# A change to a kernel

A Trainium2 kernel in raw Bass. Each change is traced through the code before it is run; then its result is given, and at the end why.

## The inputs

From the reference program:

~~~python
kernel_name = 'mk_metaformer_d4_conv_nhwc128_r4_e77193'
~~~

The reference program's inputs, by name, type and shape:

~~~text
x: float32 [2, 32, 32, 32]
L0_conv_in_proj_w: float32 [128, 32]
L0_conv_conv_w: float32 [64, 1, 3, 3]
L0_conv_conv_b: float32 [64]
L0_conv_x_proj_w: float32 [4, 40, 64]
L0_conv_dt_projs_w: float32 [4, 64, 8]
L0_conv_dt_projs_b: float32 [4, 64]
L0_conv_A_logs: float32 [256, 16]
L0_conv_Ds: float32 [256]
L0_conv_ln_w: float32 [64]
L0_conv_ln_b: float32 [64]
L0_conv_out_proj_w: float32 [32, 64]
L0_ffn_W: float32 [32, 32]
L0_ffn_V: float32 [32, 32]
L0_ffn_gamma: float32 [32]
L0_ffn_beta: float32 [32]
L1_conv_W: float32 [3, 3, 32, 32]
L1_conv_beta: float32 [3]
L1_conv_v: float32 [3]
L1_conv_bias: float32 [3]
L1_ffn_gate_w: float32 [16, 32]
L1_ffn_gate_b: float32 [16]
L1_ffn_weight1: float32 [16, 33, 128]
L1_ffn_weight2: float32 [16, 129, 32]
L2_conv_coefs: float32 [32, 32, 15]
L2_conv_bias: float32 [1, 1, 1, 32]
L2_conv_diag_bias: float32 [1, 1, 1, 32]
L2_ffn_W: float32 [32, 32]
L2_ffn_V: float32 [32, 32]
L2_ffn_gamma: float32 [32]
L2_ffn_beta: float32 [32]
L3_conv_Wq: float32 [32, 32]
L3_conv_Wk: float32 [32, 32]
L3_conv_Wv: float32 [32, 32]
L3_conv_pos1: float32 [1, 1, 2, 64, 64]
L3_conv_pos2: float32 [1, 1, 2, 16, 16]
L3_conv_pos3: float32 [1, 1, 2, 256, 256]
L3_conv_pos4: float32 [1, 1, 2, 4, 4]
L3_conv_Wo: float32 [32, 32]
L3_conv_bo: float32 [32]
L3_ffn_gate_w: float32 [16, 32]
L3_ffn_gate_b: float32 [16]
L3_ffn_weight1: float32 [16, 33, 128]
L3_ffn_weight2: float32 [16, 129, 32]
~~~

## The kernel

This version passes the check below. Parts that the changes do not touch are left out, as marked.

~~~python
import itertools
import numpy as np
import concourse.bass as bass
from concourse import mybir
from contextlib import ExitStack
F32 = mybir.dt.float32
BF16 = mybir.dt.bfloat16
I32 = mybir.dt.int32
ACT = mybir.ActivationFunctionType
ALU = mybir.AluOpType
AX_X = mybir.AxisListType.X
NB, SIDE, C = 2, 32, 32
T = SIDE * SIDE
R = NB * C
D = 64
NS = 16
WIN = 8
NW = (SIDE // WIN) ** 2
POS = WIN * WIN
L = NB * POS
RANK = 8
BANK = 512
E, HID, TOPK = 16, 128, 8
MARK = -3e38
NLEV = 5
# ... lines 26 to 43 left out
def build_program(nc, io):
    with ExitStack() as ctx:
        sig = Signals(nc, ctx)
        chain_n = {"dve": 0, "act": 0, "pool": 0}
        def sb(name, shape, dt=F32, stack=ctx):
            return stack.enter_context(nc.sbuf_tensor(name, shape, dt))
# ... lines 50 to 57 left out
        ident = sb("ident", [128, 128])
# ... lines 59 to 63 left out
        xn = xn_one[0:R]
        xn_tok = sb("xn_tok", [128, T // 128, R])
# ... lines 66 to 69 left out
        def keep_streaming(pe, dump, n):
            for _ in range(n):
                pe.matmul(dump, stream[:, 0:128], stream[:], start=True, stop=True)
# ... lines 73 to 141 left out
            def wait_out(self, eng, h=1):
                eng.wait_ge(sig["ln_out"], 2 * self.k + h + 1)
            def wait_tokens(self, eng):
                eng.wait_ge(sig["ln_scaled"], 2 * self.k + 2)
        with ExitStack() as st:
# ... lines 147 to 166 left out
            with ExitStack() as s2:
# ... lines 168 to 177 left out
                acc = sb("acc", [128, SIDE // 2, SIDE], stack=s2)
                pick_f = y_l[0:96, 0:2].rearrange("p k w d -> p (k w d)").rearrange("p (n m) -> p n m", n=NS)
                with ExitStack() as s3:
                    p_a = ps("p_a", [128, T], stack=s3)
# ... lines 182 to 185 left out
                    norm = Norm(p_a, p_b, eps6, x_tok)
# ... lines 187 to 191 left out
                    with nc.Block() as block:
                        @block.sync
                        def _(sp):
# ... lines 195 to 199 left out
                            for t, n in ((w_bc, "w_bc"), (xw, "xw"), (dtw, "dtw"), (b_dt, "b_dt"), (perm, "perm"),
                                         (skip, "skip"), (pick_f, "pick"), (w_out, "w_out"),
                                         (ln_w, "ln_w"), (ln_b, "ln_b"), (unperm, "unperm")):
                                sp.dma_start(t[:] if t is not pick_f else t, io[n]).then_inc(sig["load_scan"], 16)
                            sp.wait_ge(sig["load_scan"], 16 * 11)
# ... lines 205 to 219 left out
                        def _(pe):
# ... lines 221 to 232 left out
                            for h in range(2):
                                c = slice(h * BANK, (h + 1) * BANK)
                                norm.wait_out(pe, h)
                                pe.matmul(p_v[:, c], w_in[:, 0], xn[:, c], start=True, stop=True).then_inc(sig["xv"], 1)
# ... lines 237 to 247 left out
                        def _(dve):
# ... lines 249 to 258 left out
                            dve.scalar_tensor_tensor(acc[:], tap_rows(8, MID, MID), w_conv[:, 8:9], acc[:], ALU.mult, ALU.add).then_inc(sig["conv_lower"], 1)
# ... lines 260 to 288 left out
                with ExitStack() as s3:
                    p_t = ps("p_t", [L, NW * D], stack=s3)
                    p_w = ps("p_w", [128, 128], stack=s3)
                    p_s = ps("p_s", [128, 4, BANK], stack=s3)
                    NPAIR = NW // 2
                    with nc.Block() as block:
# ... lines 295 to 305 left out
                        def _(pe):
                            for w in range(NW):
                                for b in range(NB):
                                    rows = slice(b * D, (b + 1) * D)
# ... lines 310 to 331 left out
                        def _(dve):
# ... lines 333 to 336 left out
                            for back in range(2):
                                rows = slice(back * D, (back + 1) * D)
# ... lines 339 to 344 left out
                        def _(act):
                            act.activation(ln_one[:, 0:1], ln_one[:, 0:1], ACT.Ln, bias=1.0)
                            act.activation(ln_one[:, 1:2], ln_one[:, 1:2], ACT.Exp).then_inc(sig["ln_one"], 1)
                            for i in range(1, NPAIR, 2):
                                act.wait_ge(sig["seq_made"], i + 1)
                                copy_seq(i, act.copy).then_inc(sig["seq_copied_odd"], 1)
                with ExitStack() as s3:
# ... lines 352 to 362 left out
                    with nc.Block() as block:
# ... lines 364 to 377 left out
                        def _(act):
                            act.wait_ge(sig["ln_one"], 1)
                            for i in range(NCH):
                                k, c = cols(i)
                                act.wait_ge(sig["step_made"], i + 1)
                                act.activation(ex[:, k, c], p_d[:, i % 4], ACT.Abs, bias=b_dt[:, k:k + 1]).then_inc(sig["abs"], 1)
                                act.activation(above[:, k, c], p_d[:, i % 4], ACT.Relu, bias=b_dt[:, k:k + 1]).then_inc(sig["step_read"], 1)
                                act.wait_ge(sig["abs"], i + 1)
                                act.activation(ex[:, k, c], ex[:, k, c], ACT.Exp, scale=-1.0).then_inc(sig["exp_neg"], 1)
# ... lines 387 to 390 left out
                            for i in range(NCH):
                                k, c = cols(i)
                                act.activation(step[:, k, c], ex[:, k, c], ACT.Ln, bias=1.0).then_inc(sig["log1"], 1)
# ... lines 394 to 427 left out
                        def _(sp):
                            for i, s in enumerate(("part_hi", "part_mid", "part_lo")):
                                sp.wait_ge(sig[s], 4)
                                for k in range(2):
                                    for dst, row in ((b_parts, 0), (c_parts, 32)):
                                        sp.dma_start(dst[32 * i:32 * i + 32, k], part[i][k * R + row:k * R + row + 32]).then_inc(sig["parts_stacked"], 16)
                            sp.wait_ge(sig["parts_stacked"], 192)
            with ExitStack() as s2:
                UC = NW * L // 2
# ... lines 437 to 452 left out
                p_o = p_bb[:, 1]
# ... lines 454 to 473 left out
                with nc.Block() as block:
                    @block.tensor
                    def _(pe):
# ... lines 477 to 541 left out
                        for h in range(2):
                            pe.wait_ge(sig["y_normed"], h + 1)
                            for w in range(HW8 * h, HW8 * (h + 1)):
                                for b in range(NB):
                                    rows = slice(b * POS, (b + 1) * POS)
# ... lines 547 to 556 left out
                    def _(act):
                        def read_y(g):
                            act.wait_ge(sig["y_summed"], (g + 1) * NS)
                            act.copy(group_out(g, 0, HW8), group_in(0, HW8)).then_inc(sig["y_read"], 1)
                        def decays(u):
# ... lines 562 to 566 left out
                            src = step[:, k, c0:c0 + UC].rearrange("p (w l) -> p w l", l=L)
# ... lines 568 to 571 left out
                            act.activation(dst[:, :, 1:L], src[:, :, 1:L], ACT.Exp, scale=decay[:, k, n:n + 1]).then_inc(sig["d_a"], 1)
# ... lines 573 to 598 left out
                        def roots(h):
                            w = slice(HW8 * h, HW8 * (h + 1))
                            act.wait_ge(sig["y_sqsum"], h + 1)
                            act.activation(stat[:, 2, w], stat[:, 1, w], ACT.Sqrt, bias=eps5[:, 0:1], scale=1.0 / D).then_inc(sig["y_sd"], 1)
                        def scale_shift(h):
                            act.wait_ge(sig["y_turned"], h + 1)
                            for wy in (2 * h, 2 * h + 1):
                                src = p_img[:, 4 * wy * POS:(4 * wy + 4) * POS].rearrange("p (w y x) -> p y w x", w=4, y=WIN)
                                dst = y_img[:, WIN * wy:WIN * wy + WIN].rearrange("p y (w x) -> p y w x", w=4)
                                act.activation(dst, src, ACT.Identity, bias=ln_b[:, 0:1], scale=ln_w[:, 0:1]).then_inc(sig["y_scaled"], 1)
                        squares(0)
                        roots(0)
                        for i, w in enumerate((0, 4)):
                            act.wait_ge(sig["y_last"], i + 1)
                            act.copy(group_out(3, w, 4), group_in(w, 4)).then_inc(sig["y_last_read"], 1)
# ... lines 614 to 618 left out
                    def _(dve):
# ... lines 620 to 636 left out
                        half = lambda h: slice(HW8 * h, HW8 * (h + 1))
                        spread = lambda n, w: stat[:, n, w].rearrange("p (w a) -> p w a", a=1).broadcast_to([L, HW8, D])
                        def centre(h, src):
# ... lines 640 to 642 left out
                            dve.tensor_tensor(y_tok[:, w], src, spread(0, w), ALU.subtract).then_inc(sig["y_centred"], 1)
                        def normalise(h):
                            w = half(h)
                            dve.wait_ge(sig["y_squared"], h + 1)
                            dve.tensor_reduce(stat[:, 1, w], y_sq[:, w], AX_X, ALU.add).then_inc(sig["y_sqsum"], 1)
# ... lines 648 to 690 left out
def more(nc, io, loc):
    ctx, sig, sb, ps, chain, unchain, Norm = (loc[k] for k in ("ctx", "sig", "sb", "ps", "chain", "unchain", "Norm"))
    keep_streaming, stream = loc["keep_streaming"], loc["stream"]
    x, xn, ident, eps5, eps6, ones64, xn_tok = (loc[k] for k in ("x", "xn", "ident", "eps5", "eps6", "ones64", "xn_tok"))
    xn_one = loc["xn_one"]
    ln_sq = loc["ln_sq"]
    def halves():
        return [(h, slice(h * BANK, (h + 1) * BANK)) for h in range(2)]
    def recurrent(tag, swept, use, beside):
# ... lines 700 to 702 left out
        with ExitStack() as st:
# ... lines 704 to 711 left out
            with ExitStack() as s2:
                p_a = ps(tag + "p_a", [128, T], stack=s2)
# ... lines 714 to 717 left out
                norm = Norm(p_a, p_b, eps5)
                with nc.Block() as block:
                    @block.sync
                    def _(sp):
                        for t, src in ((w, io[tag + "_W"]), (v, io[tag + "_V"]), (gb, io[tag + "_gb"])):
                            sp.dma_start(t[:], src).then_inc(s("load"), 16)
                        beside.load(sp)
                        sp.wait_ge(*at("load", 48))
                    @block.tensor
                    def _(pe):
# ... lines 728 to 731 left out
                        norm.wait_out(pe, 1)
                        for h, c in halves():
                            for b in range(NB):
                                rows = slice(b * C, (b + 1) * C)
# ... lines 736 to 747 left out
                    def _(dve):
# ... lines 749 to 757 left out
                        dve.wait_ge(*at("sd", 1))
# ... lines 759 to 768 left out
                    def _(act):
                        norm.act(act)
                        act.wait_ge(*at("stats", 1))
                        act.activation(mv[hi, 4:5], mv[hi, 1:2], ACT.Sqrt, bias=eps5[hi, 0:1]).then_inc(s("sd"), 1)
# ... lines 773 to 780 left out
            with ExitStack() as s2:
                p_z = ps(tag + "p_z", [128, 2, BANK], stack=s2)
                if not swept:
# ... lines 784 to 787 left out
                    with nc.Block() as block:
                        @block.tensor
                        def _(pe):
# ... lines 791 to 806 left out
                            ns, columns = next(others)
                            for t in range(T):
# ... lines 809 to 814 left out
                                if t == BULK + 5:
                                    assert not columns
                                    others = itertools.chain(others, front.pe_bulk(pe))
                                    ns, columns = next(others, (0, 0))
                                if t > HALF + 4 and columns and goes(ns, columns):
                                    beats.append((ns, columns + 8))
                                    ns, columns = next(others, (0, 0))
                                    continue
                                if t > HALF + 4 and not columns:
                                    ns, columns = next(others, (0, 0))
# ... lines 825 to 845 left out
                else:
# ... lines 847 to 863 left out
                    with nc.Block() as block:
# ... lines 865 to 908 left out
                        def _(dve):
# ... lines 910 to 918 left out
                            dve.tensor_reduce(count[:], differ[:].rearrange("p n b -> p (n b)"), AX_X, ALU.max).then_inc(s("differ"), 1)
# ... lines 920 to 925 left out
            with nc.Block() as block:
# ... lines 927 to 935 left out
                def _(act):
                    act.activation(xn[C:R], by_batch[0:C, 1:T + 1, 1], ACT.Copy).then_inc(s("moved"), 1)
    with ExitStack() as st:
# ... lines 939 to 954 left out
        class Filter:
            def load(self, sp):
                sp.dma_start(wf[:], io["bin_w"]).then_inc(sig["load_bin"], 16)
                sp.dma_start(sc[:], io["bin_s"]).then_inc(sig["load_bin"], 16)
# ... lines 959 to 964 left out
            def dve_spread(self, dve, link, p):
                dve.wait_ge(sig["load_bin"], 32)
                dve.tensor_reduce(sm[:, 0:1], wf[:], AX_X, ALU.add).then_inc(sig["w_sum"], 1)
# ... lines 968 to 971 left out
            def act_root(self, act, p):
                act.wait_ge(sig["w_sqtotal"], 1)
                act.activation(sm[:, 3:4], p[0:R, T - 1:T], ACT.Sqrt, scale=1.0 / N_ALL).then_inc(sig["w_sd"], 1)
# ... lines 975 to 980 left out
            def dve_solve(self, dve, link, p):
# ... lines 982 to 997 left out
                for k in range(NLEV):
# ... lines 999 to 1001 left out
                    rows = row[:].rearrange("p (a b) -> p a b", a=1).broadcast_to([R, NLEV, NLEV + 1])
# ... lines 1003 to 1022 left out
        p_a = ps("b1p_a", [128, T], stack=st)
        p_b = ps("b1p_b", [128, T], stack=st)
        p_c = ps("b1p_c", [128, 2, BANK], stack=st)
        PART = BANK // 2
        norm = Norm(p_a, p_b, eps6)
# ... lines 1028 to 1030 left out
        with nc.Block() as block:
# ... lines 1032 to 1035 left out
            def _(pe):
                norm.pe(pe, 11)
                norm.wait_out(pe)
# ... lines 1039 to 1050 left out
            def _(act):
# ... lines 1052 to 1056 left out
                act.copy(further, inner).then_inc(sig["acts_further"], 1)
            @block.vector
            def _(dve):
                link = chain(dve, "dve")
                norm.dve(dve)
                norm.wait_out(dve)
                for n in range(NACT):
                    dve.tensor_scalar(sg[:, n], xn[:], shift(n), -0.5, ALU.add, ALU.add).then_inc(sig["act_in"], 1)
# ... lines 1065 to 1080 left out
    def experts(tag, use):
# ... lines 1082 to 1084 left out
        G = NB * E
        NTG = T // 128
        with ExitStack() as st:
# ... lines 1088 to 1106 left out
            p_a = ps(tag + "p_a", [128, T], stack=st)
# ... lines 1108 to 1110 left out
            norm = Norm(p_a, p_b, eps5)
            p_l = p_l2[0:G].rearrange("p h n -> p (h n)")
            p_m = p_a[0:G]
            p_pool, p_e, p_r = p_a[0:R, 0:G], p_b[0:C, BANK:BANK + G], p_a[0:G, BANK:BANK + C]
            p_x = [p_l2[h * R:(h + 1) * R, h] for h in range(2)]
            PER = NTG // 2
            with nc.Block() as block:
                @block.sync
                def _(sp):
                    for t, n in ((gate, tag + "_gate"), (w1, tag + "_w1"), (w2, tag + "_w2"), (b2, tag + "_b2"), (own, "own")):
                        sp.dma_start(t[:], io[n]).then_inc(s("load"), 16)
                    sp.dma_start(pooled[3 * C:], io["own_one"]).then_inc(s("load"), 16)
                    sp.wait_ge(*at("load", 96))
# ... lines 1124 to 1127 left out
                def _(pe):
# ... lines 1129 to 1131 left out
                    for h, c in halves():
                        norm.wait_out(pe, h)
# ... lines 1134 to 1160 left out
                    pe.transpose(p_r, outs[:].rearrange("p b e -> p (b e)"), ident[0:C, 0:C]).then_inc(s("out_turned"), 1)
# ... lines 1162 to 1172 left out
                def _(act):
# ... lines 1174 to 1177 left out
                    act.activation(pr[:], p_m, ACT.Exp, bias=small[:, 0:1], accum_out=small[:, 1:2]).then_inc(s("exp"), 1)
# ... lines 1179 to 1181 left out
                    take_pooled(1, act.copy)
# ... lines 1183 to 1185 left out
                def _(dve):
                    link = chain(dve, "dve")
                    norm.dve(dve)
                    for h, c in halves():
# ... lines 1190 to 1196 left out
                    pick_out(slice(0, BANK))
                    link(dve.reciprocal(small[:, 2:3], small[:, 1:2]))
                    dve.tensor_scalar(shares[:], ident[0:G, 0:G], small[:, 2:3], None, ALU.mult).then_inc(s("weights"), 1)
                    pick_out(slice(BANK, T)).then_inc(s("weights"), 1)
# ... lines 1201 to 1205 left out
                    take_pooled(0, dve.tensor_copy)
                    dve.wait_ge(*at("expert_out", 1))
                    dve.wait_ge(*at("load", 96))
                    dve.tensor_tensor(outs[:], p_e.rearrange("p (e b) -> p b e", b=NB),
                                      b2[:].rearrange("p (a e) -> p a e", a=1).broadcast_to([C, NB, E]), ALU.add).then_inc(s("biased"), 1)
                    dve.wait_ge(*at("out_turned", 1))
                    for b in range(NB):
                        ins = dve.tensor_scalar(outb[:, b], p_r, own[:, b:b + 1], small[:, 2:3], ALU.mult, ALU.mult)
                    ins.then_inc(s("outb"), 1)
                    for h, c in halves():
                        dve.wait_ge(*at("spread", h + 1))
# ... lines 1217 to 1301 stand in the diff
        HEADS = 2
        HC = C // 4 // HEADS
        JC = NB * HEADS * HC
        NJ = NB * HEADS
        KEYS = 256
        W1, W3 = (SIDE // 8) ** 2, (SIDE // 16) ** 2
        WITHIN = {2: 0, 0: 1}
        aq = sb("aq", [128, 2, 128], stack=st)
        ak = sb("ak", [128, 2, 128], stack=st)
        aqk = sb("aqk", [128, 2, 128], stack=st)
        E3C = NB * 3 * HEADS * HC
# ... lines 1313 to 1328 left out
        vv = sb("vv", [128, 2, NTG, NJ, 32], stack=st)
# ... lines 1330 to 1332 left out
        scored = sb("scored", [128, EARLY, NJ, KEYS], stack=st)
        weights = sb("weights", [128, EARLY, 2, BANK], stack=st)
        nmx = sb("anmx", [128, NU, NJ, 2], stack=st)
# ... lines 1336 to 1369 left out
        def entries(u):
            g, t = units[u]
            for j in range(NJ):
                for n in range(1 if g == 2 else 2):
                    c = slice(0, KEYS) if g == 2 else slice(n * 128, (n + 1) * 128)
                    bias = pos3[:, t % 2, j % 2] if g == 2 else pos1[:, j % 2]
                    yield j, n, c, bias
        def score(pe, dst, u, j, n=0):
            g, t = units[u]
            rows = slice(32 * j, 32 * j + 32)
# ... lines 1380 to 1384 left out
        def score_half(pe, dst, u, j, n):
            t = units[u][1]
            rows = slice(32 * j, 32 * j + 32)
            k0 = t // 2 * KEYS + n * 128
            return pe.matmul(dst[:, n * 128:(n + 1) * 128], q[rows, 0, t * 128:(t + 1) * 128], xo[rows, 0, k0:k0 + 128], start=True, stop=True)
        def biased(dve, banks, u):
            last = 0 if units[u][0] == 2 else 1
            for j, n, c, bias in entries(u):
                if n == 0:
                    dve.wait_ge(sig["at_scores"], NJ * u + j + 1)
                ins = dve.tensor_tensor_reduce(scored[:, u % EARLY, j, c], banks[j][:, c], bias, 1.0, 3e38, ALU.add, ALU.min, nmx[:, u, j, n:n + 1])
                if n == last:
                    ins.then_inc(sig["at_max"], 1)
        def shifted(dve, u):
            dve.wait_ge(sig["at_max"], NJ * (u + 1))
# ... lines 1400 to 1411 left out
        class Front:
            @staticmethod
            def load(sp):
                loads = [(aq, "at_q"), (ak, "at_k"), (av, "at_v"), (ae1, "at_e1"), (ae3, "at_e3"), (pos1, "pos1"), (pos2, "pos2"),
                         (pos3, "pos3"), (pos4, "pos4"), (abo, "at_bo"), (ao, "at_o"), (aow, "at_ow"), (centre, "centre"), (spread_var, "spread_var")]
                for t, n in loads:
                    sp.dma_start(t if n in ("at_v", "at_e3") else t[:], io[n]).then_inc(sig["load_at"], 16)
# ... lines 1419 to 1426 left out
            def add_states(self, eng, part):
# ... lines 1428 to 1430 left out
                eng.tensor_copy(xn[C:R, c], self.by_batch[0:C, states, 1]).then_inc(sig["part_added"], 1)
                eng.tensor_tensor(x[0:C, c], x[0:C, c], self.by_batch[0:C, states, 0], ALU.add).then_inc(sig["part_added"], 1)
                eng.wait_ge(sig["part_added"], 3 * part + 1)
                eng.tensor_tensor(x[C:R, c], x[C:R, c], xn[C:R, c], ALU.add).then_inc(sig["part_added"], 1)
# ... lines 1435 to 1455 left out
            def norm(self, dve, link, part):
# ... lines 1457 to 1459 left out
                turned = by_token(self.p_tok[:, a * R:b * R])
# ... lines 1461 to 1487 left out
            def centre_old(self, pe):
                pe.wait_ge(sig["weights_in"], 2 * EARLY)
                pe.matmul(self.p_tok[:, 0:128], centre[:, 0], x[:, T - 128:T], start=True, stop=False).then_inc(sig["last_centred"], 1)
# ... lines 1491 to 1497 left out
            def norm_last(self, dve, link):
# ... lines 1499 to 1505 left out
                for g in self.ORDER[2]:
                    side = 8 if g == 0 else 16
                    rows = lambda t: t.rearrange("p (y v x) -> p v y x", v=SIDE // side, x=side)
# ... lines 1509 to 1524 left out
            def copy_queries(self, dve, part, g, src):
                a, b = self.PARTS[part]
                for r, n, dst in strips(g, q[:, WITHIN[g]], 4 * a, 4 * (b - a)):
                    rows = src[:, r * SIDE:(r + n) * SIDE].rearrange("p (v y x) -> p v y x", y=n, x=8 if g == 0 else 16)
# ... lines 1529 to 1547 left out
            def score_early(self, pe, u):
                for n in range(2):
# ... lines 1550 to 1553 left out
                    if n == 0 and 0 < u < FIRST:
                        pe.wait_ge(sig["at_max"], NJ * u)
# ... lines 1556 to 1646 left out
            def pe_bulk(self, pe):
# ... lines 1648 to 1653 left out
                pe.wait_ge(sig["at_max"], NJ * FIRST)
# ... lines 1655 to 1709 left out
            def rest(self, p_z):
                p_tok, p_back, p_q, p_e = self.p_tok, self.p_back, self.p_q, self.p_e
                p_t, p_o = p_z, p_e[:, 1]
# ... lines 1713 to 1715 left out
                RUNS = ((2, 0, 0, 8), (0, 0, 8, 12), (0, 1, 12, 16), (2, 1, 16, 24))
# ... lines 1717 to 1728 left out
                with nc.Block() as block:
                    @block.tensor
                    def _(pe):
# ... lines 1732 to 1761 left out
                        def turn_run(i):
                            pe.wait_ge(sig["at_raw"], i + 1)
                            free(f"o{i}")
                            for t in range(4):
                                last = pe.transpose(ring(f"o{i}")[:, t * 128:(t + 1) * 128], raw[:, i % 2, t * 128:(t + 1) * 128], ident[:])
                            last.then_inc(sig["ring_made"], 1)
                        def turn_run_back(i):
                            was_read(pe, f"o{i}")
                            free(f"b{i}")
                            for t in range(4):
                                last = pe.transpose(ring(f"b{i}")[0:32, t * 128:(t + 1) * 128], o_norm[:, i % 2, t], ident[:])
                            last.then_inc(sig["ring_made"], 1)
                        def mix_run(i):
                            g, half, _, _ = RUNS[i]
                            was_read(pe, f"b{i}")
                            pe.matmul(p_x[half], aow[:, WITHIN[g]], og[:, i % 2], start=(i in (0, 2)), stop=(i == 3)).then_inc(sig["at_mixed"], 1)
                        def late_scores(u):
                            for j, n in [(j, n) for j in range(NJ) for n in range(1 if units[u][0] == 2 else 2)]:
                                if n == 0 and u > EARLY:
                                    pe.wait_ge(sig["at_max"], NJ * (u - 1) + j + 1)
# ... lines 1782 to 1784 left out
                        def turn_across(name, n):
                            pe.wait_ge(sig["cross_normed"], 2 - n)
                            free(name)
                            pe.transpose(ring(name)[:, 0:128], o_tok[:, n], ident[:]).then_inc(sig["ring_made"], 1)
                        def mix_across1(half):
                            was_read(pe, "x1")
                            for w in range(8 * half, 8 * half + 8):
                                pixels = p_x[w // 8].rearrange("p (u y v x) -> p u v y x", y=8, x=8, v=4)
                                for b in range(NB):
                                    pe.matmul(pixels[b * C:(b + 1) * C, w // 4 % 2, w % 4], ao[:, 1, w * C:(w + 1) * C], o_chan[:, 1, b * 64:(b + 1) * 64],
                                              start=False, stop=False)
                        def mix_across3():
                            was_read(pe, "x3")
                            for t in range(NTG):
                                dst = p_x[t % 4 // 2].rearrange("p (y v x) -> p v y x", y=16, x=16, v=2)[:, t % 2, 8 * (t // 4):8 * (t // 4) + 8]
# ... lines 1800 to 1807 stand in the diff
                        for k, g in enumerate((0, 2)):
                            for _ in self.project(pe, 2, g, p_q[:, k], 4 + k + 1):
                                pass
                        self.last_across(pe, *self.half_pieces())
                        pe.wait_ge(sig["qk_read"], 7)
                        late_scores(7)
                        values(6)
                        values(7)
                        self.last_values(pe, p_v)
                        values(8)
                        values(9)
# ... lines 1819 to 1837 left out
                        values(17)
                        late_scores(10)
                        turn(18)
                        turn(19)
                        mix_run(1)
                        values(18)
                        values(19)
                        turn_run(2)
                        late_scores(11)
                        turn(20)
                        turn(21)
# ... lines 1849 to 1861 stand in the diff
                        mix_across1(1)
                        mix_across3()
                        mix_run(3)
                    @block.vector
                    def _(dve):
                        link = chain(dve, "dve")
                        def summed(dst, prod, nth):
                            dve.wait_ge(sig["at_prod"], nth)
                            link(dve.tensor_reduce(dst, prod, AX_X, ALU.add))
                        def scores(dst, stat, pos_, lead):
                            rows, keys = dst.shape[1], dst.shape[2]
                            folded = dst.rearrange("p r k -> p (r k)").rearrange("p (a m) -> p a m", a=lead)
                            bias = pos_.rearrange("p (a m) -> p a m", a=1).broadcast_to([128, lead, pos_.shape[1]])
                            link(dve.scalar_tensor_tensor(folded, folded, HC_SCALE, bias, ALU.mult, ALU.add))
                            link(dve.tensor_reduce(stat, dst, AX_X, ALU.max))
                            dve.tensor_tensor(dst, dst, stat.rearrange("p (r a) -> p r a", a=1).broadcast_to([128, rows, keys]),
                                              ALU.subtract).then_inc(sig["across_shifted"], 1)
                        def scores1(h):
                            n = W1 * W1
                            rows = slice(h * W1, (h + 1) * W1)
                            summed(sc1[:, rows].rearrange("p r k -> p (r k)"), prod1[:, h].rearrange("p (m c) -> p m c", c=HC), h + 1)
                            scores(sc1[:, rows], st1[:, 0, rows], pos2[:, h * n:(h + 1) * n], 1)
# ... lines 1884 to 1886 left out
                        def sums(src, stat, nth):
                            dve.wait_ge(sig["at_exp_across"], nth)
                            link(dve.tensor_reduce(stat[:, 1], src, AX_X, ALU.add))
                            link(dve.reciprocal(stat[:, 2], stat[:, 1]))
                        def finish1(h):
                            n = W1 * HC
                            rows = slice(h * W1, (h + 1) * W1)
                            sums(sc1[:, rows], st1[:, :, rows], h + 1)
                            outs = prod1[:, h, 0:n]
                            summed(outs, pv1[:, h].rearrange("p (m j) -> p m j", j=W1), 4 + h)
                            over_ = st1[:, 2, rows].rearrange("p (w a) -> p w a", a=1)
# ... lines 1898 to 1911 left out
                        def divide(i):
# ... lines 1913 to 1915 left out
                            src = ring(f"o{i}").rearrange("p (t j c) -> p t j c", t=4, c=32)
                            over = rden[:, i % 2].rearrange("p (t j a) -> p t j a", t=4, a=1)
                            link(dve.reciprocal(over, src[:, :, :, HC:HC + 1]))
                            dve.tensor_tensor(o_norm[:, i % 2, :, 0:16].rearrange("p t (j c) -> p t j c", c=HC), src[:, :, :, 0:HC],
                                              over.broadcast_to([128, 4, NJ, HC]), ALU.mult).then_inc(read_sem(f"o{i}"), 1)
# ... lines 1921 to 1949 left out
                    def _(act):
                        def early_exponentials(u):
                            act.activation(weights[:, u], weights[:, u], ACT.Exp, scale=-1.0).then_inc(sig["at_exp"], 1)
                        def exponentials(u):
                            for j, n, c, _ in entries(u):
                                act.wait_ge(sig["at_max"], NJ * u + j + 1)
# ... lines 1956 to 1958 left out
                        def late_weights(s):
# ... lines 1960 to 1962 left out
                            if u in BY_ACT:
                                act.copy(weights[:, u % EARLY, n], ring(f"s{s}")).then_inc(read_sem(f"s{s}"), 1)
                            else:
                                act.activation(weights[:, u % EARLY, n], ring(f"s{s}"), ACT.Exp, scale=-1.0).then_inc(read_sem(f"s{s}"), 1)
                        def raw_copy(i):
# ... lines 1968 to 1970 left out
                            act.copy(raw[:, i % 2], p_o).then_inc(sig["at_raw"], 1)
                        def copy_run(i):
                            g, half, _, _ = RUNS[i]
# ... lines 1974 to 1977 left out
                            src = ring(f"b{i}")[0:32].rearrange("p (u v y x) -> p u v y x", v=SIDE // side, y=side, x=side)
# ... lines 1979 to 1985 left out
                        def copy_across_out(name, n):
                            made(act, name)
                            act.copy(o_chan[:, n], ring(name)[:, 0:128]).then_inc(read_sem(name), 1)
# ... lines 1989 to 2049 left out
    with ExitStack() as st:
        o_tok = sb("o_tok", [128, T // 128, NB, C], stack=st)
        p_o = ps("fp_o", [128, T // 128 * R], stack=st)
        with nc.Block() as block:
# ... lines 2054 to 2059 left out
            def _(dve):
                dve.wait_ge(sig["out_turned"], 1)
                dve.tensor_copy(o_tok[:].rearrange("p j b c -> p (j b c)"), p_o[:]).then_inc(sig["out_tok"], 1)
            @block.sync
            def _(sp):
                sp.wait_ge(sig["out_tok"], 1)
                for b in range(NB):
                    sp.dma_start(io["out"][b].rearrange("(j p) c -> p j c", p=128), o_tok[:, :, b, :]).then_inc(sig["stored"], 16)
                sp.wait_ge(sig["stored"], 32)
def scan_orders():
# ... lines 2070 to 2081 left out
    along = np.argsort(np.array([curve(WIN, i, j) for j in range(WIN) for i in range(WIN)]))
    rows = [(b, int(q)) for q in along for b in range(NB)]
# ... lines 2084 to 2123 left out
    return np.concatenate([v, v], axis=0)
# ... lines 2125 to 2130 left out
def pack(i):
# ... lines 2132 to 2139 left out
    w_bc = np.zeros((2, D, 2, 2, 2, NS), np.float32)
# ... lines 2141 to 2144 left out
    a["w_bc"] = w_bc.reshape(2 * D, 2, 4 * NS)
    a["xw"] = xp[:, :RANK].transpose(1, 0, 2)
    a["dtw"] = i[p + "dt_projs_w"].transpose(2, 0, 1)
    a["b_dt"] = i[p + "dt_projs_b"].reshape(2, 2, D).transpose(0, 2, 1).reshape(128, 2)
    a["a_log"] = i[p + "A_logs"].reshape(2, 2, D, NS).transpose(0, 2, 1, 3).reshape(128, 2, NS)
    a["skip"] = np.broadcast_to(i[p + "Ds"].reshape(1, 4, D), (L, 4, D))
    a["w_out"] = two(i[p + "out_proj_w"].T)
    a["ln_w"] = twice(i[p + "ln_w"].reshape(D, 1))
    a["ln_b"] = twice(i[p + "ln_b"].reshape(D, 1))
    for l in ("L0", "L2"):
        a[l + "_W"] = twice(i[l + "_ffn_W"].T)
        v = np.zeros((2 * C, 128), np.float32)
        v[:C, :C] = i[l + "_ffn_V"].T
        v[C:, :C] = np.eye(C, dtype=np.float32)
        a[l + "_V"] = v
        gb = np.zeros((2 * C, 2), np.float32)
        gb[C:, 0] = i[l + "_ffn_gamma"]
        gb[C:, 1] = i[l + "_ffn_beta"]
        a[l + "_gb"] = gb
    a["bin_w"] = twice(i["L1_conv_W"].transpose(2, 0, 1, 3).reshape(C, 9 * C))
    a["bin_s"] = column(np.concatenate([i["L1_conv_beta"], i["L1_conv_v"], i["L1_conv_bias"]]), R)
    for l in ("L1", "L3"):
        a[l + "_gate"] = np.concatenate([two(i[l + "_ffn_gate_w"].T), np.tile(i[l + "_ffn_gate_b"].reshape(1, E), (1, NB))])
        w = i[l + "_ffn_weight1"]
        o = np.zeros((3 * C + 3, 6, HID), np.float32)
        for e in range(E):
            o[e % 3 * C:(e % 3 + 1) * C, e // 3] = w[e, :C]
            o[3 * C + e % 3, e // 3] = w[e, C]
        a[l + "_w1"] = o
        a[l + "_w2"] = i[l + "_ffn_weight2"][:, :HID].transpose(1, 0, 2)
# ... lines 2175 to 2180 stand in the diff
    ok = np.zeros((2, 2, 32, 2, 2, 2, C), np.float32)
    for b in range(2):
        oq[b, :, :4, :, b, 0] = w["q"][:, [2, 0]].transpose(2, 3, 1, 0)
        for h in range(2):
            ok[b, h, :4, :, b, h] = w["k"][:, [2, 0], h].transpose(2, 1, 0)
    a["at_q"] = oq.reshape(128, 2, 128)
    a["at_k"] = ok.reshape(128, 2, 128)
    o = np.zeros((2, C, 2, 2, 8), np.float32)
    e1 = np.zeros((2, C, 2, 3, 8), np.float32)
    for b in range(2):
        o[b, :, :, b] = w["v"][:, [2, 0]].reshape(C, 2, 8)
        for t, n in enumerate("qkv"):
            e1[b, :, b, t] = w[n][:, 1].reshape(C, 8)
    a["at_v"] = every_other(o.reshape(2 * C, 2, 16))
    a["at_e1"] = every_other(e1.reshape(2 * C, 2, 24))
    e3 = np.zeros((2, C, 2, 3, 8), np.float32)
    for b in range(2):
        for t, n in enumerate("qkv"):
            e3[b, :, b, t] = w[n][:, 3].reshape(C, 8)
    a["at_e3"] = every_other(e3.reshape(2 * C, 48))
    wo = i["L3_conv_Wo"].reshape(4, 8, C)
    o = np.zeros((2, 128, 512), np.float32)
# ... lines 2203 to 2208 left out
    o = np.zeros((32, 2, 2, C), np.float32)
    for b in range(2):
        for n, g in enumerate((2, 0)):
            o[b * 8:(b + 1) * 8, n, b] = wo[g]
    a["at_ow"] = o.reshape(32, 2, 2 * C)
    a["at_bo"] = twice(i["L3_conv_bo"].reshape(C, 1))
    pos = i["L3_conv_pos1"].reshape(2, 64, 64)
    o = np.full((128, 2, 128), MASKED, np.float32)
# ... lines 2217 to 2223 left out
def kernel(**inputs):
# ... lines 2225 to 2228 left out
    io = {n: nc.dram_tensor(f"in_{n}", a.shape, mybir.dt.from_np(a.dtype), kind="ExternalInput").ap()
          for n, a in arrays.items()}
    io["out"] = nc.dram_tensor("out_x", (NB, T, C), F32, kind="ExternalOutput").ap()
# ... lines 2232 to 2234 left out
~~~

## The check

Each version is built for the chip and then run in the instruction-level simulator with its race detector on. The run must end, and the outputs must be finite and agree with the reference within bounds. A version can fail by a data race, a semaphore race, a deadlock, NaN or inf, wrong values, a read of memory that it has not written, or a refusal by the build. The simulator fills memory that was never written with NaN and refuses most reads of bytes that still belong to an earlier tile.

## Change 1, to the kernel above

~~~diff
--- before.py
+++ after.py
@@ -1217,85 +1217,90 @@
                         dve.tensor_tensor(x[:, c], x[:, c], p_x[h], ALU.add)
                     unchain(link, "dve")
     experts("L1", 0)
+    NSUM = 3 * SIDE + 2
     with ExitStack() as st:
         ew = sb("ew", [R, NBASIS, R], stack=st)
         eb = sb("eb", [R, 2], stack=st)
-        sr = sb("sr", [R, SIDE], stack=st)
-        scl = sb("scl", [R, SIDE], stack=st)
-        dg = sb("dg", [R, SIDE], stack=st)
-        tot = sb("tot", [R, 2], stack=st)
+        esum = sb("esum", [128, T // 128, NSUM], stack=st)
+        sums = sb("sums", [R, NSUM], stack=st)
+        sr, scl, dg = (sums[:, k * SIDE:(k + 1) * SIDE] for k in range(3))
+        sd, sa = (sums[:, 3 * SIDE + k:3 * SIDE + k + 1].broadcast_to([R, SIDE]) for k in range(2))
         rc = sb("rc", [R, 3, SIDE], stack=st)
-        acc = sb("eacc", [R, SIDE, SIDE], stack=st)
-        low = sb("elow", [R, SIDE, SIDE], stack=st)
+        positive = sb("epos", [R, T], stack=st)
+        SLOPE = 0.01
         p_a = ps("e2p_a", [128, T], stack=st)
         p_b = ps("e2p_b", [128, T], stack=st)
         p_c = ps("e2p_c", [128, 2, BANK], stack=st)
         p_r = ps("e2p_r", [128, 2, BANK], stack=st)
+        p_s = p_a[0:R, 0:NSUM]
         norm = Norm(p_a, p_b, eps6)
-        xi = xn[:].rearrange("p (i j) -> p i j", j=SIDE)
         with nc.Block() as block:
             @block.sync
             def _(sp):
                 sp.dma_start(ew[:], io["eq_w"]).then_inc(sig["load_eq"], 16)
                 sp.dma_start(eb[:], io["eq_b"]).then_inc(sig["load_eq"], 16)
-                sp.wait_ge(sig["load_eq"], 32)
+                sp.dma_start(esum[:], io["eq_sum"]).then_inc(sig["load_eq"], 16)
+                sp.wait_ge(sig["load_eq"], 48)
             @block.tensor
             def _(pe):
                 norm.pe(pe, 6)
-                pe.wait_ge(sig["load_eq"], 32)
-                norm.wait_out(pe)
+                pe.wait_ge(sig["load_eq"], 48)
+                for j in range(T // 128):
+                    last = pe.matmul(p_s, xn_tok[:, j], esum[:, j], start=(j == 0), stop=(j == T // 128 - 1))
+                last.then_inc(sig["eq_sums"], 1)
                 turned = xn[:].rearrange("p (i j) -> p j i", j=SIDE)
                 half = lambda h: (p_c[h * R:(h + 1) * R, h], 16 * h)
+                norm.wait_out(pe)
                 for h, c in halves():
                     pe.matmul(half(h)[0], ew[:, 9], xn[:, c], start=True, stop=False)
+                pe.wait_ge(sig["eq_sums"], 2)
+                bias = lambda k: eb[:, k:k + 1].broadcast_to([R, SIDE])
+                along = [(ew[:, 8], sr), (ew[:, 7], scl), (ew[:, 11], dg), (ew[:, 13], sd), (ew[:, 14], sa), (ident[0:R, 0:R], bias(0))]
+                diagonal = [(ew[:, 2], sr), (ew[:, 3], scl), (ew[:, 0], dg), (ew[:, 1], sd), (ew[:, 4], sa), (ident[0:R, 0:R], bias(1))]
+                down = [(ew[:, 5], scl), (ew[:, 6], sr), (ew[:, 12], dg)]
+                for n in range(6):
+                    for rows, terms in ((slice(0, R), along), (slice(R, 2 * R), diagonal)):
+                        k, what = terms[n]
+                        pe.matmul(p_r[rows, 0, 0:SIDE], k, what, start=(n == 0), stop=(n == 5))
+                for n, (k, what) in enumerate(down):
+                    last = pe.matmul(p_r[0:R, 0, SIDE:2 * SIDE], k, what, start=(n == 0), stop=(n == 2))
+                last.then_inc(sig["eq_lines"], 1)
                 for h in range(2):
-                    last = pe.matmul(half(h)[0], ew[:, 10], turned[:, 16 * h:16 * h + 16], start=False, stop=True)
+                    pe.matmul(half(h)[0], ew[:, 10], turned[:, 16 * h:16 * h + 16], start=False, stop=False)
+                keep_streaming(pe, norm.dump, 2)
+                pe.wait_ge(sig["eq_lines"], 3)
+                rows_of = lambda h: rc[:, 0, 16 * h:16 * h + 16].rearrange("p (i a) -> p i a", a=1).broadcast_to([R, 16, SIDE])
+                columns = rc[:, 1].rearrange("p (a j) -> p a j", a=1).broadcast_to([R, 16, SIDE])
+                for h in range(2):
+                    pe.matmul(half(h)[0][:, 16 * h:16 * h + 15 * (SIDE + 1) + 1:SIDE + 1], ident[0:R, 0:R], rc[:, 2, 16 * h:16 * h + 16], start=False, stop=False)
+                for h in range(2):
+                    pe.matmul(half(h)[0], ident[0:R, 0:R], rows_of(h), start=False, stop=False)
+                for h in range(2):
+                    last = pe.matmul(half(h)[0], ident[0:R, 0:R], columns, start=False, stop=True)
                 last.then_inc(sig["eq_full"], 1)
-                pe.wait_ge(sig["eq_sums"], 1)
-                sd = tot[:, 0:1].broadcast_to([R, SIDE])
-                sa = tot[:, 1:2].broadcast_to([R, SIDE])
-                along = [(8, sr[:]), (7, scl[:]), (11, dg[:]), (13, sd), (14, sa)]
-                down = [(5, scl[:]), (6, sr[:]), (12, dg[:])]
-                diagonal = [(2, sr[:]), (3, scl[:]), (0, dg[:]), (1, sd), (4, sa)]
-                for n in range(5):
-                    for rows, terms in ((slice(0, R), along), (slice(R, 2 * R), diagonal)):
-                        k, src = terms[n]
-                        last = pe.matmul(p_r[rows, 0, 0:SIDE], ew[:, k], src, start=(n == 0), stop=(n == 4))
-                last.then_inc(sig["eq_lines"], 1)
-                for n, (k, src) in enumerate(down):
-                    last = pe.matmul(p_r[0:R, 1, 0:SIDE], ew[:, k], src, start=(n == 0), stop=(n == 2))
-                last.then_inc(sig["eq_lines"], 1)
-                keep_streaming(pe, norm.dump, 17)
+                keep_streaming(pe, norm.dump, 12)
             @block.scalar
             def _(act):
                 norm.act(act)
+                act.wait_ge(sig["eq_lines"], 1)
+                act.copy(rc[:, 2], p_r[R:2 * R, 0, 0:SIDE]).then_inc(sig["eq_lines"], 1)
+                for h, c in halves():
+                    act.wait_ge(sig["eq_full"], 1)
+                    act.activation(positive[:, c], p_c[h * R:(h + 1) * R, h], ACT.Relu, scale=1.0 - SLOPE).then_inc(sig["eq_full"], 1)
             @block.vector
             def _(dve):
                 link = chain(dve, "dve")
                 norm.dve(dve)
-                norm.wait_out(dve)
-                dve.tensor_reduce(scl[:], xn[:].rearrange("p (i j) -> p j i", j=SIDE), AX_X, ALU.add)
-                link(dve.tensor_reduce(sr[:], xi, AX_X, ALU.add))
-                link(dve.tensor_copy(dg[:], xn[:, 0:T:SIDE + 1]))
-                link(dve.tensor_reduce(tot[:, 0:1], dg[:], AX_X, ALU.add))
-                dve.tensor_reduce(tot[:, 1:2], sr[:], AX_X, ALU.add).then_inc(sig["eq_sums"], 1)
+                dve.wait_ge(sig["eq_sums"], 1)
+                dve.tensor_copy(sums[:], p_s).then_inc(sig["eq_sums"], 1)
                 dve.wait_ge(sig["eq_lines"], 1)
-                dve.wait_ge(sig["load_eq"], 32)
-                link(dve.tensor_scalar(rc[:, 0], p_r[0:R, 0, 0:SIDE], eb[:, 0:1], None, ALU.add))
-                dve.wait_ge(sig["eq_full"], 1)
-                along = rc[:, 0].rearrange("p (i a) -> p i a", a=1).broadcast_to([R, SIDE, SIDE])
-                down = rc[:, 1].rearrange("p (a j) -> p a j", a=1).broadcast_to([R, SIDE, SIDE])
-                for h in range(2):
-                    i = slice(16 * h, 16 * h + 16)
-                    dve.tensor_tensor(acc[:, i], p_c[h * R:(h + 1) * R, h].rearrange("p (i j) -> p i j", j=SIDE), along[:, i], ALU.add)
-                link(dve.tensor_scalar(rc[:, 2], p_r[R:2 * R, 0, 0:SIDE], eb[:, 1:2], None, ALU.add))
-                dve.wait_ge(sig["eq_lines"], 2)
-                link(dve.tensor_copy(rc[:, 1], p_r[0:R, 1, 0:SIDE]))
-                link(dve.tensor_tensor(acc[:], acc[:], down, ALU.add))
-                diag = acc[:].rearrange("p i j -> p (i j)")[:, 0:T:SIDE + 1]
-                link(dve.tensor_tensor(diag, diag, rc[:, 2], ALU.add))
-                link(dve.scalar_tensor_tensor(low[:], acc[:], 0.01, acc[:], ALU.mult, ALU.max))
-                dve.tensor_tensor(x[:], x[:], low[:].rearrange("p i j -> p (i j)"), ALU.add)
+                dve.tensor_copy(rc[:, 0:2].rearrange("p k j -> p (k j)"), p_r[0:R, 0, 0:2 * SIDE]).then_inc(sig["eq_lines"], 1)
+                for h, c in halves():
+                    dve.wait_ge(sig["eq_full"], 1)
+                    link(dve.scalar_tensor_tensor(x[:, c], p_c[h * R:(h + 1) * R, h], SLOPE, x[:, c], ALU.mult, ALU.add))
+                for h, c in halves():
+                    dve.wait_ge(sig["eq_full"], 2 + h)
+                    dve.tensor_tensor(x[:, c], x[:, c], positive[:, c], ALU.add)
                 unchain(link, "dve")
     with ExitStack() as st:
         NTG = T // 128
@@ -1800,8 +1805,9 @@
                                 last = pe.matmul(dst, ao[:, 0, t * R:(t + 1) * R], o_chan[:, 0], start=False, stop=(t == 5))
                             last.then_inc(sig["at_mixed"], 1)
                         self.centre_new(pe)
+                        keep_streaming(pe, p_o, 4)
                         self.sum_squares(pe)
-                        keep_streaming(pe, p_o, 1)
+                        keep_streaming(pe, p_o, 2)
                         for s in range(6):
                             values(s)
                             keep_streaming(pe, p_q[:, 1], 2)
@@ -1849,13 +1855,18 @@
                         turn_run_back(2)
                         values(20)
                         values(21)
+                        pe.wait_ge(sig["at_max"], NJ * 12)
+                        keep_streaming(pe, self.p_tok[:], 5)
                         mix_run(2)
                         turn(22)
                         turn(23)
+                        keep_streaming(pe, self.p_tok[:], 2)
                         values(22)
                         values(23)
+                        keep_streaming(pe, self.p_tok[:], 2)
                         turn_across("x1", 1)
                         turn_run(3)
+                        keep_streaming(pe, self.p_tok[:], 1)
                         mix_across1(0)
                         turn_across("x3", 0)
                         turn_run_back(3)
@@ -2175,6 +2186,11 @@
         a[l + "_b2"] = i[l + "_ffn_weight2"][:, HID].T
     cf = i["L2_conv_coefs"]
     a["eq_w"] = two(cf.transpose(0, 2, 1))
+    i_of, j_of = np.divmod(np.arange(T).reshape(T // 128, 128).T, SIDE)
+    line = np.arange(SIDE)
+    on = (i_of == j_of)[:, :, None]
+    a["eq_sum"] = np.concatenate([i_of[:, :, None] == line, j_of[:, :, None] == line, on & (i_of[:, :, None] == line),
+                                  on, np.ones((128, T // 128, 1), bool)], axis=2).astype(np.float32)
     a["eq_b"] = twice(np.stack([i["L2_conv_bias"].reshape(C), i["L2_conv_diag_bias"].reshape(C)], axis=1))
     w = {n: i["L3_conv_W" + n].reshape(C, 4, 2, 4) for n in "qkv"}
     oq = np.zeros((2, 2, 32, 2, 2, 2, C), np.float32)
~~~

### Trace

**Step 1. Hunks in order.**
- Set-up: `sr`, `scl`, `dg`, `tot`, `acc`, `low` go. `esum` [128, 8, 98], `sums` [64, 98], `positive` [64, 1024] and `p_s = p_a[0:R, 0:98]` come.
- Sync: a third load on `load_eq`; the waits become 48.
- Tensor: sums by matmul into `p_s`; `p_r` bank 0 holds along, diagonal and down; identity matmuls add rows, columns and diagonal into `p_c`. `eq_sums`, `eq_lines` and `eq_full` change counts.
- Scalar: copies the diagonal into `rc[:, 2]` and makes `positive`.
- Vector: copies `sums` and `rc[:, 0:2]`, then two passes over `x`.
- Attention: streaming into `p_o` (4 and 2 instead of 1), a new wait `at_max` ≥ `NJ * 12`, streaming into `self.p_tok[:]`.
- Host: `eq_sum` array.

**Step 2. The host array.** `np.arange(1024).reshape(8, 128).T` gives [128, 8] with token j*128+p. The final store's `"(j p) c -> p j c"` uses the same order, and `xn_tok` is [128, 8, R]. Columns are 32 for i, 32 for j, 32 for the diagonal, 1 diagonal mark and 1 one: 98 = `NSUM`. `sr` sums over j at fixed i, as the old reduction did; `scl` sums over i; `dg` picks x[i,i]; column 96 is the diagonal total `sd`, column 97 the full total `sa`. The order agrees with the slices.

**Step 3. Is `xn_tok` complete, and `p_a` free, when `p_s` is written?** The matmuls now stand before `norm.wait_out(pe)`. The Norm body is left out. `wait_tokens` shows that scaled tokens are signalled by `ln_scaled`, and `wait_out` concerns the later `ln_out`. The backward transpose inside `norm.pe` has to consume scaled tokens, so PE has that wait behind it if the transpose reads `xn_tok`. Scaling comes after the reads of the forward tokens, and the experts also put `p_pool` in `p_a`. The unseen lines stay a residual risk; no printed line contradicts this order.

**Step 4. `eq_sums`.** PE's last of 8 matmuls increments 0 to 1. DVE waits 1, copies `p_s` to `sums` and increments to 2. PE waits 2 before any use of `sr`, `scl`, `dg`, `sd`, `sa`. Only DVE's copy can supply the second count, after the first. Matmuls complete in order, so j = 0 (start), 3 (middle) and 7 (stop) are all in when the first count arrives.

**Step 5. `p_r` bank 0.** For n = 0, along starts on partitions 0–63, columns 0–31, and diagonal starts on 64–127. The Trainium skill's PSUM page says a start clears bits over the written quadrants of the bank, so these groups are independent. Both end at n = 5. Then `down` starts at partitions 0–63, columns 32–63: it clears along's bits, but not its data, and nothing accumulates into along afterwards. Down n = 1, 2 add on set bits. The coefficients match the old lists; the sixth terms, identity times `bias(0)` and `bias(1)`, replace the two DVE additions of `eb`. PE waited for `load_eq` 48, which covers `ew`, `eb` and `esum`.

**Step 6. `eq_lines`.** PE makes it 1 on the last down matmul. ACT and DVE both wait 1, then each adds one; PE waits 3, which needs both. ACT reads bank 0 on partitions 64–127, DVE on 0–63: different quadrants. `rc[:, 0:2]` gets along and down, `rc[:, 2]` the diagonal; these are disjoint bytes, all written before PE reads `rc`.

**Step 7. `p_c`.** h = 0 uses bank 0, partitions 0–63; h = 1 uses bank 1, partitions 64–127. The start with `ew[:, 9]` covers 512 columns, and every later matmul has start False. Diagonal at h = 0: 0, 33, …, 495; at h = 1: 16, 49, …, 511. Each is 16 elements, local row i at column 16h+i, inside the bank. `rows_of(h)` repeats 16 values over 32 columns; `columns` repeats 32 values over 16 rows; both are 512 long. The stop falls on the last pass, and `eq_full` is set by the final h = 1 matmul.

**Step 8. Arithmetic after `eq_full`.** `positive` is relu(0.99v). DVE adds 0.01v, then `positive`: for v > 0 the sum is v, else 0.01v, equal to the old max(0.01v, v). ACT raises `eq_full` to 2 after h = 0 and 3 after h = 1; DVE waits 2 and 3. The first-pass `x` writes are linked, so the second pass reads finished `x`. One PSUM and one SBUF input per instruction is legal.

**Step 9. Do ACT and DVE meet in `p_c`?** Both wait only for `eq_full` ≥ 1 and both read h = 0 first: `p_c[0:64, 0]`, the same bank and quadrants. The PSUM page says that two engines reading one bank × quadrant in the same cycle collide on silicon, reads included. Nothing orders this pair. For memory contents neither writes, so it is not a read/write race. Whether the simulator's detector counts read against read is not stated; this is the open risk, and it is a real hardware hazard.

**Step 10. Streaming in this block.** `norm.dump` is written after `eq_sums` 2 and after `wait_out`, so `p_s` and the normalised outputs have been taken. The removed DVE `wait_out` has no remaining reader on DVE: it touches `x` only after `eq_full`, which follows PE's own `wait_out`.

**Step 11. Attention.** `NJ * 12` is 48. Runs end at 24 half units, so units are 0–11 and `biased` gives 4 counts each: 48 is reachable. `late_scores(11)` is issued before the wait, and `turn_run(2)` too, so `divide(2)` is not held by it. Is `p_tok` free? After count 48 every score has been read from its bank; whether the ring also uses `p_tok` stands in omitted lines. Width is 8*64 = 512 columns, one bank. The four matmuls into `p_o` now precede `sum_squares`; no earlier user of `p_o` in that block is printed.

**Step 12. Space.** `acc` and `low` free 8192 bytes per partition; `esum` takes 3136 and `positive` 4096, and `sums` replaces small buffers of similar size. PSUM stays at eight banks.

**Step 13. Weighing.** Counts, shapes, coefficients and the leaky form all close. The only open matters are the simultaneous read of `p_c` by ACT and DVE, which would make it a bank conflict if reads count, and the unseen users of `p_tok` and `p_o`. The riskiest new access is the write to `p_tok`, closed as far as printed by `pe.wait_ge(sig["at_max"], NJ * 12)`. The forecast is a pass, with B as the main alternative.

Verdict before the run: it passes the check (chance of passing: 66 in 100).

### Result

The version failed with a data race.

~~~text
PsumBankConflict: PSUM bank conflict (core 0): Activation READ(e2p_c) and the earlier DVE READ(e2p_c) both use PSUM bank 4, partitions 0-31, and nothing orders them: the earlier instruction is DVE instruction #385 and engine Activation is only synchronized with DVE instructions through #384.
Prior Instruction I-4528 : DVE TensorScalarPtr wait:S[eq_full]>=1 out=[dt.float32@x_set:[[1024, 64], [1, 512]]] in=[dt.float32@e2p_c_set:[[1024, 64], [1, 512]], 0.01, dt.float32@x_set:[[1024, 64], [1, 512]]] op0=AluOpType.mult reverse0=False op1=AluOpType.add reverse1=False apply_transpose=False is_tensor_scalar_addr=False is_scalar_tensor_tensor=True is_tensor_tensor_scan=False negate_second_output=False  update:S[chain_dve]++1
Current Instruction I-4498 : ACT Activation wait:S[eq_full]>=1 out=[dt.float32@epos_set:[[1024, 64], [1, 512]]] in=[dt.float32@e2p_c_set:[[1024, 64], [1, 512]], 0, 0.99, 0] func=ActivationFunctionType.Relu  update:S[eq_full]++1
~~~

## Trying a fix

Step 9 found it: DVE #385 (`scalar_tensor_tensor`) and ACT's Relu both wait only for `eq_full` ≥ 1 and read `e2p_c` bank 4, partitions 0-31 included. DVE needs ACT's completed read; counts 2 and 3 already signal it, per half.

~~~diff
--- before.py
+++ after.py
@@ -1297,5 +1297,5 @@
                 dve.tensor_copy(rc[:, 0:2].rearrange("p k j -> p (k j)"), p_r[0:R, 0, 0:2 * SIDE]).then_inc(sig["eq_lines"], 1)
                 for h, c in halves():
-                    dve.wait_ge(sig["eq_full"], 1)
+                    dve.wait_ge(sig["eq_full"], 2 + h)
                     link(dve.scalar_tensor_tensor(x[:, c], p_c[h * R:(h + 1) * R, h], SLOPE, x[:, c], ALU.mult, ALU.add))
                 for h, c in halves():
~~~

Count 2 arrives after ACT's read of half 0, count 3 after half 1. While DVE reads half 0, ACT can read only half 1, in another bank. ACT still waits only for PE's count 1, so no cycle arises, and the second DVE loop's waits stay satisfied. No count or space changes. The remaining risk is a later fault in attention, where new streaming writes `p_o` and `self.p_tok` beside readers in left-out lines. Chance of passing: 85 in 100.

The patched version passed the check.

The run confirms that DVE's reads of `p_c` are now ordered behind ACT's in each half; the patched version was not run on a chip. The patch cures the fault. It gives up DVE reading half 0 while ACT reads the same half, which the rule forbids anyway, and DVE starting before ACT's first Relu ends. The second loop's `2 + h` waits now repeat the first loop's. The forecast's worry over `p_o` and `self.p_tok` rested on left-out lines; the check passed with that streaming unchanged.

## Why change 1 failed

The rule that decides the case is in the Trainium skill's PSUM page: two engines may not be in one bank × quadrant at once, reads against reads included. A shared wait on PE's count orders each reader after PE, not one reader after the other.

Before the change DVE alone read `p_c` here, so its own queue kept those reads apart. A chip would be harmed when the two reads overlap in time: the page gives `PSUM_COLLISION` for ScalarE-read with VectorE-read, and says that colliding readers mostly get wrong data.

The trace in hindsight. Step 9 found the pair exactly, but left open "Whether the simulator's detector counts read against read", though the page it cites includes reads against reads. That was enough to close it as a fault on the printed waits. Step 13 ranked a proven hazard below a pass. Its list of "the only open matters" also leaves out the unseen Norm lines, which Step 3 kept as a residual risk.

Step 11 uses issue order rightly, to show that the count of 48 can be reached, and leaves open whether the ring uses `p_tok`. Step 13 slips on this point: it names the write to `p_tok` the riskiest new access, ahead of the unordered reads of `p_c`, and calls it closed as far as printed by a wait on `at_max`, which says nothing about a ring user of `p_tok`. The patched version leaves that streaming unchanged and passes. The counts in Step 8 are right: they order `positive` before the adds, but not the two PSUM reads.

To carry over. When a change brings a second engine to a PSUM tile, check that the two engines' accesses to each bank × quadrant, reads against reads included, are ordered by semaphores; a shared wait on the producer does not order them.
